# A change to a kernel

A Trainium2 kernel in raw Bass. Each change is traced through the code before it is run; then its result is given, and at the end why.

## The inputs

From the reference program:

~~~python
kernel_name = 'mk_flamingo_gated_d1_seqx_r8_53bad9'
~~~

The reference program's inputs, by name, type and shape:

~~~text
x: float32 [8, 128, 512]
ctx_4096: float32 [8, 128, 512]
mask_BxSxS2_bk0: bool [8, 128, 128]
g_xattn: float32 [1]
g_ffn: float32 [1]
L0_xattn_position_bias: float32 [32, 128, 128]
L0_xattn_ln_weight: float32 [512]
L0_xattn_w_q: float32 [4096, 512]
L0_xattn_w_k: float32 [4096, 512]
L0_xattn_w_v: float32 [4096, 512]
L0_xattn_w_out: float32 [512, 4096]
L0_ffn_lora_A: float32 [8, 16, 512]
L0_ffn_lora_B: float32 [8, 512, 16]
L0_ffn_W: float32 [512, 512]
L0_ffn_bias: float32 [512]
L0_ffn_lora_weights: float32 [8]
~~~

## The kernel

This version passes the check below.

~~~python
import concourse.bass as bass
from concourse import mybir
from contextlib import ExitStack
FP32 = mybir.dt.float32
FP32R = mybir.dt.float32r
U8 = mybir.dt.uint8
ALU = mybir.AluOpType
ACT = mybir.ActivationFunctionType
AX = mybir.AxisListType
B, S, D = 8, 128, 512
H, DH = 32, 128
P = 128
NC = D // P
HB = B // 2
HT = HB * S
PAIRS = H // 2
N_LORA, RANK = 8, 16
EPS = 1e-5
SQ = 32
NSQ = S // SQ
OWN = HB - 1
WARM_UP = 18
LORA_SCALE = 2.0
MASKED = 1e30
def gated_block(nc, x, ctx_t, mask, g_xattn, g_ffn, bias, ln_w, wq, wk, wv, wo,
                lora_a, lora_bt, w_t, ffn_bias, lora_w, out):
    stack = ExitStack()
    with stack:
        def sb(name, shape, dt=FP32):
            return stack.enter_context(nc.sbuf_tensor(name, shape, dt))
        def ps(name):
            return stack.enter_context(nc.psum_tensor(name, [P, 512], FP32))
        def sem(name):
            return stack.enter_context(nc.semaphore(name))
        x_tok = sb("x_tok", [P, B, D])
        acc = sb("acc", [P, B, D])
        xn_hi = sb("xn_hi", [P, NC, B * S], FP32R)
        xn_lo = sb("xn_lo", [P, NC, B * S], FP32R)
        cx_hi = sb("cx_hi", [P, NC, B * S], FP32R)
        cx_lo = sb("cx_lo", [P, NC, B * S], FP32R)
        wqk_stage = sb("wqk_stage", [P, 2, 2, D])
        wqk_hi = sb("wqk_hi", [P, 2, 2, D], FP32R)
        wqk_lo = sb("wqk_lo", [P, 2, 2, D], FP32R)
        wv_stage = sb("wv_stage", [P, NC, 2 * DH])
        wv_hi = sb("wv_hi", [P, NC, 2 * DH], FP32R)
        wv_lo = sb("wv_lo", [P, NC, 2 * DH], FP32R)
        wo_stage = sb("wo_stage", [P, 2, D])
        wo_hi = sb("wo_hi", [P, 2, D], FP32R)
        wo_lo = sb("wo_lo", [P, 2, D], FP32R)
        q_t = sb("q_t", [P, HT])
        k_t = sb("k_t", [P, HT])
        v_tok = sb("v_tok", [P, 2, HB, 2 * DH])
        at_hi = sb("at_hi", [P, 2, HT], FP32R)
        at_lo = sb("at_lo", [P, 2, HT], FP32R)
        scores = sb("scores", [P, HT])
        prob = sb("prob", [P, HT])
        prob_t = sb("prob_t", [P, HT])
        prob_dram = nc.dram_tensor("prob_scratch", (2, P, HT), FP32).ap()
        bias_stage = sb("bias_stage", [P, 2, S])
        bias_mask = sb("bias_mask", [P, 2, HB, S])
        mask_u8 = sb("mask_u8", [P, B, S], U8)
        mask_add = sb("mask_add", [P, B, S])
        row_used = sb("row_used", [P, B])
        row_best = sb("row_best", [P, B])
        neg_max_t = sb("neg_max_t", [P, HB])
        row_sum = sb("row_sum", [P, HB])
        row_inv = sb("row_inv", [P, HB])
        ident = sb("ident", [P, P])
        neg_half = sb("neg_half", [P, 2, HB])
        ln_w_b = sb("ln_w_b", [P, D])
        ffn_bias_b = sb("ffn_bias_b", [P, D])
        bn = sb("bn", [P, B, 6])
        mean_var = sb("mean_var", [P, B, 2])
        norm_in = sb("norm_in", [P, 2, B])
        norm_out = sb("norm_out", [P, 2, B])
        norm_v = sb("norm_v", [P, 2, B])
        gate_in = sb("gate_in", [P, 2])
        gate = sb("gate", [P, 2])
        lora_w_col = sb("lora_w_col", [P, 1])
        lora_a_sb = sb("lora_a_sb", [P, D])
        lora_b_sb = sb("lora_b_sb", [P, D])
        wf_hi = sb("wf_hi", [P, NC, D], FP32R)
        wf_lo = sb("wf_lo", [P, NC, D], FP32R)
        wf = wqk_stage[:, :, :, :].rearrange("p a b n -> p (a b) n")
        scores_b, prob_b = (t[:, :].rearrange("p (b n) -> p b n", b=HB) for t in (scores, prob))
        ve, rms_in, rstd, rms = norm_in[:, 0, :], norm_in[:, 1, :], norm_out[:, 0, :], norm_out[:, 1, :]
        ve_inv, neg_mean = norm_v[:, 0, :], norm_v[:, 1, :]
        ps_s, ps_q, ps_k, ps_t, ps_pv, ps_z = (ps(n) for n in ("ps_s", "ps_q", "ps_k", "ps_t", "ps_pv", "ps_z"))
        ps_x = [ps("ps_x0"), ps("ps_x1")]
        ps_f = [ps_q, ps_k]
        x_in = [sem(f"x_in{t}") for t in range(B)]
        cx_first_in = [sem(f"cx_first_in{c}") for c in range(NC)]
        cx_second_in, first_k_in = sem("cx_second_in"), sem("first_k_in")
        wqk_in = [sem(f"wqk_in{j}") for j in range(2)]
        wv_in, wo_in, bias_in, mask_in = sem("wv_in"), sem("wo_in"), sem("bias_in"), sem("mask_in")
        gate_ld, ln_w_in, lora_in, wf_in = sem("gate_ld"), sem("ln_w_in"), sem("lora_in"), sem("wf_in")
        out_stored = sem("out_stored")
        cx_hi_done, cx_first_split = sem("cx_hi_done"), sem("cx_first_split")
        cx_second_split, cx_second_rest = sem("cx_second_split"), sem("cx_second_rest")
        first_k_hi, first_k_split, first_v_rest = sem("first_k_hi"), sem("first_k_split"), sem("first_v_rest")
        wqk_hi_done = [sem(f"wqk_hi_done{j}") for j in range(2)]
        wqk_split = [sem(f"wqk_split{j}") for j in range(2)]
        wv_hi_done, wv_split, wo_hi_done, wo_split = (sem(n) for n in ("wv_hi_done", "wv_split", "wo_hi_done", "wo_split"))
        consts = sem("consts")
        norm_in_ready, norm_out_ready = sem("norm_in_ready"), sem("norm_out_ready")
        rstd_ready, y_done, xs_done = (sem(n) for n in ("rstd_ready", "y_done", "xs_done"))
        own_y_done = sem("own_y_done")
        z_turned, z_hi_done, z_split = sem("z_turned"), sem("z_hi_done"), sem("z_split")
        pool_step, vec_step = sem("pool_step"), sem("vec_step")
        q_done, q_copied, k_done, k_copied = (sem(n) for n in ("q_done", "q_copied", "k_done", "k_copied"))
        s_done, bm_ready, s_biased, neg_max, exp_done, row_inv_done, row_scale, p_norm, p_turned, p_sent = (
            sem(n) for n in ("s_done", "bm_ready", "s_biased", "neg_max", "exp_done", "row_inv_done", "row_scale", "p_norm", "p_turned", "p_sent"))
        pt_in, pv_done, at_hi_done, at_split = (sem(n) for n in ("pt_in", "pv_done", "at_hi_done", "at_split"))
        v_done, v_copied = sem("v_done"), sem("v_copied")
        o_done, o_added = sem("o_done"), sem("o_added")
        gate_ready, mask_ready, used_ready = sem("gate_ready"), sem("mask_ready"), sem("used_ready")
        lora_scaled, m_done, m_added, m_hi_done, m_split = (sem(n) for n in ("lora_scaled", "m_done", "m_added", "m_hi_done", "m_split"))
        x_gated = sem("x_gated")
        bias_gated, x2_done, z_normed, x2_biased, f_done, f_out = (
            sem(n) for n in ("bias_gated", "x2_done", "z_normed", "x2_biased", "f_done", "f_out"))
        block = stack.enter_context(nc.Block())
        def as_f32(ap):
            return ap.bitcast(FP32)
        ctx_stage = [v_tok[:, :, :, :].rearrange("p s b n -> p (s b n)").rearrange("p (c n) -> p c n", c=NC),
                     acc[:, HB:B, :]]
        xs = [lora_a_sb[:, :], lora_b_sb[:, :], scores[:, :], prob[:, :]] + [lora_a_sb[:, :], lora_b_sb[:, :]] * 2
        def turned(n):
            if n < HB:
                return (ps_z, ps_pv, ps_s, ps_t)[n]
            return ps_z if n % 2 == 0 else ps_t
        def tokens(t):
            return slice(t * S, (t + 1) * S)
        def half(s):
            return slice(s * HT, (s + 1) * HT)
        @block.sync
        def _(sp):
            def load_wqk(p, j):
                sp.dma_start(wqk_stage[:, j, 0, :], wq[2 * p + j]).then_inc(wqk_in[j], 16)
                sp.dma_start(wqk_stage[:, j, 1, :], wk[2 * p + j]).then_inc(wqk_in[j], 16)
            sp.dma_start(ctx_stage[0][:, 0, :], ctx_t[0, :, 0, :]).then_inc(cx_first_in[0], 16)
            sp.dma_start(wqk_stage[:, 0, 1, :], wk[0]).then_inc(first_k_in, 16)
            for c in range(1, NC):
                sp.dma_start(ctx_stage[0][:, c, :], ctx_t[0, :, c, :]).then_inc(cx_first_in[c], 16)
            sp.dma_start(wv_stage[:, :, :], wv[0]).then_inc(wv_in, 16)
            for t in range(HB):
                sp.dma_start(x_tok[:, t, :], x[t]).then_inc(x_in[t], 16)
            load_wqk(0, 1)
            sp.dma_start(ln_w_b[:, :], ln_w.partition_broadcast(P)).then_inc(ln_w_in, 16)
            sp.dma_start(wqk_stage[:, 0, 0, :], wq[0]).then_inc(wqk_in[0], 16)
            for t in range(HB, B):
                sp.dma_start(x_tok[:, t, :], x[t]).then_inc(x_in[t], 16)
            sp.dma_start(mask_u8[:, :, :], mask).then_inc(mask_in, 16)
            sp.dma_start(bias_stage[:, :, :], bias[0]).then_inc(bias_in, 16)
            sp.dma_start(ctx_stage[1], ctx_t[1]).then_inc(cx_second_in, 16)
            sp.dma_start(wo_stage[:, :, :], wo[0]).then_inc(wo_in, 16)
            sp.dma_start(gate_in[:, 0:1], g_xattn.partition_broadcast(P)).then_inc(gate_ld, 16)
            sp.dma_start(gate_in[:, 1:2], g_ffn.partition_broadcast(P)).then_inc(gate_ld, 16)
            sp.dma_start(ffn_bias_b[:, :], ffn_bias.partition_broadcast(P)).then_inc(gate_ld, 16)
            def move_probs(p, k):
                u = 4 * p + k
                sp.wait_ge(p_turned, u + 1)
                sp.dma_start(prob_dram[k % 2], prob[:, :]).then_inc(p_sent, 16)
                sp.wait_ge(p_sent, 16 * (u + 1))
                if not (isinstance(u, int) and u == 0):
                    sp.wait_ge(pv_done, u)
                for j in range(NSQ):
                    sp.dma_start(prob_t[j * SQ:(j + 1) * SQ, :].rearrange("a (i r) -> a i r", i=NSQ),
                                 prob_dram[k % 2, :, j * P:(j + 1) * P].rearrange("(i a) r -> a i r", a=SQ)).then_inc(pt_in, 16)
            def prefetch(p, k):
                if k == 0:
                    sp.wait_ge(wqk_split[0], p + 1)
                    load_wqk(p + 1, 0)
                if k == 1:
                    sp.wait_ge(wqk_split[1], p + 1)
                    load_wqk(p + 1, 1)
                    sp.wait_ge(wv_split, p + 1)
                    sp.dma_start(wv_stage[:, :, :], wv[p + 1]).then_inc(wv_in, 16)
                if k == 2:
                    sp.wait_ge(bm_ready, 4 * p + 4)
                    sp.dma_start(bias_stage[:, :, :], bias[p + 1]).then_inc(bias_in, 16)
                if k == 3:
                    sp.wait_ge(wo_split, p + 1)
                    sp.dma_start(wo_stage[:, :, :], wo[p + 1]).then_inc(wo_in, 16)
            sp.wait_ge(first_v_rest, 1)
            for k in range(4):
                move_probs(0, k)
                prefetch(0, k)
            sp.wait_ge(z_turned, B)
            sp.dma_start(lora_a_sb[:, :], lora_a).then_inc(lora_in, 16)
            sp.dma_start(lora_b_sb[:, :], lora_bt).then_inc(lora_in, 16)
            sp.dma_start(lora_w_col[:, :], lora_w).then_inc(lora_in, 16)
            with sp.Fori(1, PAIRS - 1) as p:
                for k in range(4):
                    move_probs(p, k)
                    prefetch(p, k)
            for j in range(2):
                sp.wait_ge(wqk_split[j], PAIRS)
            sp.dma_start(wf, w_t).then_inc(wf_in, 16)
            for k in range(4):
                move_probs(PAIRS - 1, k)
            for t in range(B):
                sp.wait_ge(f_out, t + 1)
                sp.dma_start(out[t], acc[:, t, :]).then_inc(out_stored, 16)
            sp.wait_ge(out_stored, 16 * B)
        @block.gpsimd
        def _(pool):
            step = [0]
            def link(ins):
                step[0] += 1
                ins.then_inc(pool_step, 1)
                pool.wait_ge(pool_step, step[0])
            g = nc.gpsimd
            link(g.memset(ident[:, :], 0.0))
            link(g.affine_select(out=ident[:, :], in_=ident[:, :], compare_op=ALU.not_equal, fill=1.0,
                                 base=0, pattern=[[-1, P]], channel_multiplier=1))
            g.memset(neg_half[:, :, :], -0.5).then_inc(consts, 1)
            pool.wait_ge(consts, 1)
            def norm_scales(s):
                h = slice(s * HB, (s + 1) * HB)
                pool.wait_ge(norm_in_ready, s + 1)
                g.tensor_tensor(out=norm_out[:, :, h], in0=norm_in[:, :, h], in1=neg_half[:, :, :],
                                op=ALU.pow).then_inc(norm_out_ready, 1)
            def bias_and_mask(p, k):
                s, j = k // 2, k % 2
                if k == 0:
                    pool.wait_ge(bias_in, 16 * (p + 1))
                if not (isinstance(p, int) and 4 * p + k < 2):
                    pool.wait_ge(s_biased, 4 * p + k - 1)
                g.tensor_tensor(out=bias_mask[:, j, :, :],
                                in0=bias_stage[:, j, :].unsqueeze(1).to_broadcast([P, HB, S]),
                                in1=mask_add[:, s * HB:(s + 1) * HB, :], op=ALU.add).then_inc(bm_ready, 1)
            pool.wait_ge(wv_hi_done, 1)
            g.tensor_tensor(out=wv_lo[:, NC // 2:, :], in0=wv_stage[:, NC // 2:, :],
                            in1=as_f32(wv_hi[:, NC // 2:, :]), op=ALU.subtract).then_inc(first_v_rest, 1)
            norm_scales(0)
            pool.wait_ge(rstd_ready, 1)
            g.tensor_scalar(acc[:, OWN, :], x_tok[:, OWN, :], rstd[:, OWN:OWN + 1], neg_mean[:, OWN:OWN + 1],
                            ALU.mult, ALU.add).then_inc(own_y_done, 1)
            pool.wait_ge(wqk_hi_done[0], 1)
            g.tensor_tensor(out=wqk_lo[:, 0, 0, :], in0=wqk_stage[:, 0, 0, :],
                            in1=as_f32(wqk_hi[:, 0, 0, :]), op=ALU.subtract).then_inc(wqk_split[0], 1)
            pool.wait_ge(mask_in, 16)
            g.tensor_scalar(mask_add[:, :, :], mask_u8[:, :, :], MASKED, -MASKED, ALU.mult, ALU.add).then_inc(mask_ready, 1)
            pool.wait_ge(mask_ready, 1)
            bias_and_mask(0, 0)
            for c in range(NC // 2):
                pool.wait_ge(cx_hi_done, NC + c + 1)
                g.tensor_tensor(out=cx_lo[:, c, half(1)], in0=ctx_stage[1][:, c, :],
                                in1=as_f32(cx_hi[:, c, half(1)]), op=ALU.subtract).then_inc(cx_second_split, 1)
            norm_scales(1)
            for k in range(1, 4):
                bias_and_mask(0, k)
            with pool.Fori(1, PAIRS - 1) as p:
                for k in range(4):
                    bias_and_mask(p, k)
            pool.wait_ge(lora_in, 48)
            g.tensor_scalar(lora_b_sb[:, :], lora_b_sb[:, :], lora_w_col[:, 0:1], LORA_SCALE,
                            ALU.mult, ALU.mult).then_inc(lora_scaled, 1)
            pool.wait_ge(gate_ready, 1)
            g.tensor_scalar(ffn_bias_b[:, :], ffn_bias_b[:, :], gate[:, 1:2], 1.0,
                            ALU.mult, ALU.mult).then_inc(bias_gated, 1)
            pool.wait_ge(bias_gated, 1)
            for k in range(4):
                bias_and_mask(PAIRS - 1, k)
            def x2_scale(t):
                pool.wait_ge(x2_done, t + 1)
                link(g.tensor_scalar(ve[:, t:t + 1], mean_var[:, t, 1:2], EPS, None, ALU.add))
                link(g.tensor_tensor(out=rstd[:, t:t + 1], in0=ve[:, t:t + 1], in1=neg_half[:, 0, 0:1], op=ALU.pow))
                g.tensor_scalar(neg_mean[:, t:t + 1], mean_var[:, t, 0:1], rstd[:, t:t + 1], -1.0,
                                ALU.mult, ALU.mult).then_inc(rstd_ready, 1)
            def x2_bias(t):
                pool.wait_ge(z_normed, t + 1)
                g.tensor_tensor(out=x_tok[:, t, :], in0=x_tok[:, t, :], in1=ffn_bias_b[:, :],
                                op=ALU.add).then_inc(x2_biased, 1)
            for s in range(2):
                for t in range(s * HB, (s + 1) * HB):
                    x2_scale(t)
                for t in range(s * HB, (s + 1) * HB):
                    x2_bias(t)
        @block.tensor
        def _(pe):
            def three(o, l_hi, l_lo, r_hi, r_lo, start, stop):
                nc.tensor.matmul(o, l_hi, r_hi, start=start, stop=False)
                nc.tensor.matmul(o, l_hi, r_lo, start=False, stop=False)
                return nc.tensor.matmul(o, l_lo, r_hi, start=False, stop=stop)
            def project(k, key, arriving=False):
                s, j = k // 2, k % 2
                o, r_hi, r_lo = (ps_k, cx_hi, cx_lo) if key else (ps_q, xn_hi, xn_lo)
                for c in range(NC):
                    if arriving:
                        pe.wait_ge(cx_first_split, c + 1)
                    w = slice(c * DH, (c + 1) * DH)
                    last = three(o[:, :], wqk_hi[:, j, int(key), w], wqk_lo[:, j, int(key), w],
                                 r_hi[:, c, half(s)], r_lo[:, c, half(s)], c == 0, c == NC - 1)
                last.then_inc(k_done if key else q_done, 1)
            def values_bank(s, i):
                for b in (2 * i, 2 * i + 1):
                    o = ps_x[i][:, (b % 2) * 2 * DH:(b % 2 + 1) * 2 * DH]
                    for c in range(NC):
                        last = three(o, cx_hi[:, c, tokens(s * HB + b)], cx_lo[:, c, tokens(s * HB + b)],
                                     wv_hi[:, c, :], wv_lo[:, c, :], c == 0, c == NC - 1)
                last.then_inc(v_done, 1)
            def values(s, added):
                for i in range(2):
                    pe.wait_ge(o_added, added + i)
                    values_bank(s, i)
            def turn(src, n, ready, count):
                pe.wait_ge(ready, count)
                if n >= HB:
                    pe.wait_ge(z_split, n - 1)
                for c in range(NC):
                    last = nc.tensor.transpose(turned(n)[:, c * P:(c + 1) * P], src[:, c * P:(c + 1) * P], ident[:, :])
                last.then_inc(z_turned, 1)
            def out_tile(first, b, wo_pair, units, copied=None):
                if b == 0:
                    pe.wait_ge(wo_split, wo_pair + 1)
                    pe.wait_ge(at_split, units)
                if b < 2 and copied is not None:
                    pe.wait_ge(v_copied, copied)
                else:
                    pe.wait_ge(o_added, first + b - 1)
                for j in range(2):
                    last = three(ps_x[b % 2][:, :], at_hi[:, j, tokens(b)], at_lo[:, j, tokens(b)],
                                 wo_hi[:, j, :], wo_lo[:, j, :], j == 0, j == 1)
                last.then_inc(o_done, 1)
            def score(p, k):
                u = 4 * p + k
                pe.wait_ge(q_copied, u + 1)
                pe.wait_ge(k_copied, u + 1)
                if not (isinstance(u, int) and u == 0):
                    pe.wait_ge(s_biased, u)
                for b in range(HB):
                    last = nc.tensor.matmul(ps_s[:, tokens(b)], q_t[:, tokens(b)], k_t[:, tokens(b)], start=True, stop=True)
                last.then_inc(s_done, 1)
            def attend(p, k):
                u, s, j = 4 * p + k, k % 4 // 2, k % 2
                pe.wait_ge(pt_in, 16 * NSQ * (u + 1))
                if j == 0:
                    pe.wait_ge(v_copied, u + 2)
                if not (isinstance(u, int) and u == 0):
                    pe.wait_ge(at_split, u)
                pt = prob_t[:, :].rearrange("p (i b r) -> p b i r", i=NSQ, b=HB)
                for b in range(HB):
                    last = nc.tensor.matmul(ps_pv[:, tokens(b)], v_tok[:, s, b, j * DH:(j + 1) * DH],
                                            pt[:, b, :, :], start=True, stop=True)
                last.then_inc(pv_done, 1)
            def unit(p, k, first=False, last=False):
                u = 4 * p + k
                out_from = None if k % 2 == 0 else 8 * p - 6 + 2 * k
                score(p, k)
                if out_from is not None:
                    for b in range(2):
                        out_tile(out_from, b, p - (k == 1), u - 1, copied=u + 1)
                nk = (k + 1) % 4
                pe.wait_ge(wqk_split[nk % 2], p + 1 + (k == 3))
                project(nk, False)
                if not (first and k == 0):
                    project(nk, True)
                if out_from is not None:
                    for b in range(2, HB):
                        out_tile(out_from, b, p - (k == 1), u - 1)
                if not (first and k == 0):
                    attend(p, k - 1)
                if first and k == 2:
                    values_bank(1, 1)
                elif k % 2 == 0 and not first and not (last and k == 2):
                    pe.wait_ge(wv_split, p + 1)
                    values(k // 2, 8 * p - 5 + 2 * k)
                if last:
                    for c in ((0, 1), (2,), (3,))[k]:
                        merge(c)
            def merge(c):
                if c == 0:
                    pe.wait_ge(lora_scaled, 1)
                else:
                    pe.wait_ge(m_added, c)
                nc.tensor.matmul(ps_z[:, :], lora_a_sb[:, c * P:(c + 1) * P], lora_b_sb[:, :],
                                 start=True, stop=True).then_inc(m_done, 1)
            def ffn(t):
                pe.wait_ge(z_split, B + t + 1)
                if t == 0:
                    pe.wait_ge(m_split, NC)
                if t >= 2:
                    pe.wait_ge(f_out, t - 1)
                for c in range(NC):
                    last = three(ps_f[t % 2][:, :], xn_hi[:, c, tokens(t)], xn_lo[:, c, tokens(t)],
                                 wf_hi[:, c, :], wf_lo[:, c, :], c == 0, c == NC - 1)
                last.then_inc(f_done, 1)
            def turn_x(t):
                turn(xs[t], t, xs_done, t + 1)
            pe.wait_ge(consts, 1)
            for _ in range(WARM_UP):
                nc.tensor.matmul(ps_s[:, :P], ident[:, :], ident[:, :], start=True, stop=True)
            pe.wait_ge(first_k_split, 1)
            project(0, True, arriving=True)
            pe.wait_ge(wv_split, 1)
            pe.wait_ge(first_v_rest, 1)
            values_bank(0, 0)
            values_bank(0, 1)
            pe.wait_ge(wqk_split[1], 1)
            pe.wait_ge(k_copied, 1)
            project(1, True)
            for t in range(HB):
                turn_x(t)
            pe.wait_ge(wqk_split[0], 1)
            pe.wait_ge(z_split, HB)
            project(0, False)
            unit(0, 0, first=True)
            pe.wait_ge(cx_second_split, NC // 2)
            pe.wait_ge(cx_second_rest, NC // 2)
            pe.wait_ge(v_copied, 1)
            values_bank(1, 0)
            turn_x(4)
            turn_x(5)
            score(0, 1)
            turn_x(6)
            turn_x(7)
            project(2, True)
            pe.wait_ge(z_split, B)
            project(2, False)
            attend(0, 0)
            for k in range(2, 4):
                unit(0, k, first=True)
            with pe.Fori(1, PAIRS - 1) as p:
                for k in range(4):
                    unit(p, k)
            p = PAIRS - 1
            for k in range(3):
                unit(p, k, last=True)
            def turn_z(t):
                turn(acc[:, t, :], B + t, z_normed, t + 1)
            score(p, 3)
            for b in range(HB):
                out_tile(8 * p, b, p, 4 * p + 2)
            values(1, 8 * p + 3)
            turn_z(0)
            turn_z(1)
            attend(p, 2)
            ffn(0)
            turn_z(2)
            attend(p, 3)
            ffn(1)
            turn_z(3)
            for b in range(HB):
                out_tile(8 * p + 4, b, p, 4 * p + 4, copied=4 * p + 4)
            for t in range(2, B):
                ffn(t)
                if t + 2 < B:
                    turn_z(t + 2)
        @block.scalar
        def _(act):
            a = nc.scalar
            def z_hi(n):
                act.wait_ge(z_turned, n + 1)
                a.copy(xn_hi[:, :, tokens(n % B)], turned(n)[:, :].rearrange("p (c n) -> p c n", c=NC)).then_inc(z_hi_done, 1)
            def copy_q(u):
                act.wait_ge(q_done, u + 1)
                if not (isinstance(u, int) and u == 0):
                    act.wait_ge(s_done, u)
                a.copy(q_t[:, :], ps_q[:, :]).then_inc(q_copied, 1)
            def copy_k(u):
                act.wait_ge(k_done, u + 1)
                if not (isinstance(u, int) and u == 0):
                    act.wait_ge(s_done, u)
                a.copy(k_t[:, :], ps_k[:, :]).then_inc(k_copied, 1)
            def copy_v_bank(blocks, s, i):
                act.wait_ge(v_done, 2 * blocks + i + 1)
                a.copy(v_tok[:, s, 2 * i:2 * i + 2, :].rearrange("p b n -> p (b n)"), ps_x[i][:, :]).then_inc(v_copied, 1)
            def copy_v(blocks, s):
                for i in range(2):
                    copy_v_bank(blocks, s, i)
            def attended_hi(u, j):
                act.wait_ge(pv_done, u + 1)
                a.copy(at_hi[:, j, :], ps_pv[:, :]).then_inc(at_hi_done, 1)
            def exps(u):
                act.wait_ge(neg_max, u + 1)
                if not (isinstance(u, int) and u == 0):
                    act.wait_ge(p_sent, 16 * u)
                for b in range(HB):
                    last = a.activation(prob[:, tokens(b)], scores[:, tokens(b)], ACT.Exp, bias=neg_max_t[:, b:b + 1],
                                        scale=1.0, accum_out=row_sum[:, b:b + 1])
                last.then_inc(exp_done, 1)
            def hi_wqk(n, j, used):
                act.wait_ge(wqk_in[j], 32 * n - 16 * (j == 0))
                if used is not None:
                    act.wait_ge(k_done, used)
                a.copy(wqk_hi[:, j, :, :], wqk_stage[:, j, :, :]).then_inc(wqk_hi_done[j], 1)
            def hi_wv(n, used):
                act.wait_ge(wv_in, 16 * n)
                if used is not None:
                    act.wait_ge(v_done, used)
                a.copy(wv_hi[:, :, :], wv_stage[:, :, :]).then_inc(wv_hi_done, 1)
            def hi_wo(n, used):
                act.wait_ge(wo_in, 16 * n)
                if used is not None:
                    act.wait_ge(o_done, used)
                a.copy(wo_hi[:, :, :], wo_stage[:, :, :]).then_inc(wo_hi_done, 1)
            def hi_cx(s, c):
                act.wait_ge(cx_second_in if s else cx_first_in[c], 16)
                a.copy(cx_hi[:, c, half(s)], ctx_stage[s][:, c, :]).then_inc(cx_hi_done, 1)
            def layer_norm(t):
                a.activation(acc[:, t, :], x_tok[:, t, :], ACT.Identity, bias=neg_mean[:, t:t + 1],
                             scale=rstd[:, t:t + 1]).then_inc(y_done, 1)
            def weights_hi(p, k, first):
                if k == 2:
                    hi_wo(p + 1, None if first else 8 * p)
                    hi_wqk(p + 2, 0, 4 * p + 3)
                if k == 3:
                    hi_wqk(p + 2, 1, 4 * p + 4)
                    hi_wv(p + 2, 4 * p + 4)
            def unit(p, k, first=False, last=False):
                u = 4 * p + k
                if k % 2 == 0:
                    attended_hi(u - 2, 0)
                exps(u)
                if last and k == 2:
                    hi_wo(p + 1, 8 * p)
                if not last:
                    weights_hi(p, k, first)
                copy_q(u + 1)
                copy_k(u + 1)
                if k % 2 == 0:
                    attended_hi(u - 1, 1)
                    if first:
                        copy_v_bank(1, 1, 1)
                    elif not (last and k == 2):
                        copy_v(2 * p + k // 2, k // 2)
                if last:
                    for c in ((0, 1), (2,), ())[k]:
                        merged_hi(c)
            def merged_hi(c):
                act.wait_ge(m_added, c + 1)
                a.copy(wf_hi[:, c, :], wf[:, c, :]).then_inc(m_hi_done, 1)
            hi_cx(0, 0)
            act.wait_ge(first_k_in, 16)
            a.copy(wqk_hi[:, 0, 1, :], wqk_stage[:, 0, 1, :]).then_inc(first_k_hi, 1)
            for c in range(1, NC):
                hi_cx(0, c)
            hi_wv(1, None)
            copy_k(0)
            hi_wqk(1, 1, None)
            act.wait_ge(wqk_in[0], 16)
            a.copy(wqk_hi[:, 0, 0, :], wqk_stage[:, 0, 0, :]).then_inc(wqk_hi_done[0], 1)
            act.wait_ge(rstd_ready, 1)
            for t in range(OWN):
                layer_norm(t)
            for t in range(HB):
                z_hi(t)
            copy_v(0, 0)
            for c in range(NC):
                hi_cx(1, c)
            copy_q(0)
            def second_norm(t):
                c = t - HB
                act.wait_ge(*((cx_second_split, c + 1) if c < NC // 2 else (cx_second_rest, c - NC // 2 + 1)))
                layer_norm(t)
            act.wait_ge(rstd_ready, 2)
            second_norm(4)
            second_norm(5)
            exps(0)
            copy_q(1)
            second_norm(6)
            second_norm(7)
            copy_k(1)
            act.wait_ge(gate_ld, 48)
            a.activation(gate[:, :], gate_in[:, :], ACT.Tanh).then_inc(gate_ready, 1)
            z_hi(4)
            z_hi(5)
            copy_v_bank(1, 1, 0)
            z_hi(6)
            z_hi(7)
            for k in range(1, 4):
                unit(0, k, first=True)
            with act.Fori(1, PAIRS - 1) as p:
                for k in range(4):
                    unit(p, k)
            p = PAIRS - 1
            for k in range(3):
                unit(p, k, last=True)
            def norm_z(t):
                act.wait_ge(rstd_ready, 2 + t + 1)
                a.activation(acc[:, t, :], x_tok[:, t, :], ACT.Identity, bias=neg_mean[:, t:t + 1],
                             scale=rstd[:, t:t + 1]).then_inc(z_normed, 1)
            u = 4 * p + 3
            exps(u)
            merged_hi(3)
            norm_z(0)
            norm_z(1)
            copy_v_bank(2 * p + 1, 1, 0)
            copy_v_bank(2 * p + 1, 1, 1)
            norm_z(2)
            z_hi(B)
            z_hi(B + 1)
            norm_z(3)
            attended_hi(u - 1, 0)
            z_hi(B + 2)
            attended_hi(u, 1)
            z_hi(B + 3)
            norm_z(4)
            norm_z(5)
            z_hi(B + 4)
            norm_z(6)
            z_hi(B + 5)
            norm_z(7)
            z_hi(B + 6)
            z_hi(B + 7)
        @block.vector
        def _(dve):
            v = nc.vector
            step = [0]
            def link(ins):
                step[0] += 1
                ins.then_inc(vec_step, 1)
                dve.wait_ge(vec_step, step[0])
            def stats(t):
                link(v.bn_stats(bn[:, t, :], x_tok[:, t, :]))
                return v.bn_aggr(mean_var[:, t, :], bn[:, t, :])
            def z_lo(n):
                dve.wait_ge(z_hi_done, n + 1)
                o = xn_lo[:, :, tokens(n % B)]
                v.tensor_tensor(o, turned(n)[:, :].rearrange("p (c n) -> p c n", c=NC),
                                as_f32(xn_hi[:, :, tokens(n % B)]), ALU.subtract).then_inc(z_split, 1)
            def scale_x(t):
                if t == OWN:
                    dve.wait_ge(own_y_done, 1)
                else:
                    dve.wait_ge(y_done, t + (t < OWN))
                if t == 0:
                    dve.wait_ge(ln_w_in, 16)
                if t >= HB:
                    dve.wait_ge(z_turned, max(t - 1, HB))
                v.scalar_tensor_tensor(out=xs[t], in0=acc[:, t, :], scalar=rms[:, t:t + 1],
                                       in1=ln_w_b[:, :], op0=ALU.mult, op1=ALU.mult).then_inc(xs_done, 1)
            def lo(hi_done, n, out_lo, whole, hi, done):
                dve.wait_ge(hi_done, n)
                v.tensor_tensor(out_lo, whole, as_f32(hi), ALU.subtract).then_inc(done, 1)
            def lo_wqk(n, j):
                lo(wqk_hi_done[j], n, wqk_lo[:, j, :, :], wqk_stage[:, j, :, :], wqk_hi[:, j, :, :], wqk_split[j])
            def lo_wv(n):
                lo(wv_hi_done, n, wv_lo[:, :, :], wv_stage[:, :, :], wv_hi[:, :, :], wv_split)
            def lo_wo(n):
                lo(wo_hi_done, n, wo_lo[:, :, :], wo_stage[:, :, :], wo_hi[:, :, :], wo_split)
            def attended_lo(u, j):
                lo(at_hi_done, u + 1, at_lo[:, j, :], ps_pv[:, :], at_hi[:, j, :], at_split)
            def softmax_in(u, j):
                dve.wait_ge(s_done, u + 1)
                dve.wait_ge(bm_ready, u + 1)
                if not (isinstance(u, int) and u == 0):
                    dve.wait_ge(exp_done, u)
                    dve.wait_ge(p_turned, u)
                v.tensor_tensor(scores_b, ps_s[:, :].rearrange("p (b n) -> p b n", b=HB),
                                bias_mask[:, j, :, :], ALU.add).then_inc(s_biased, 1)
                dve.wait_ge(s_biased, u + 1)
                v.tensor_reduce(neg_max_t[:, :], scores_b, AX.X, ALU.max, negate=True).then_inc(neg_max, 1)
            def softmax_out(u, s):
                dve.wait_ge(exp_done, u + 1)
                v.reciprocal(row_inv[:, :], row_sum[:, :]).then_inc(row_inv_done, 1)
                dve.wait_ge(row_inv_done, u + 1)
                v.tensor_tensor(row_inv[:, :], row_inv[:, :], row_used[:, s * HB:(s + 1) * HB], ALU.mult).then_inc(row_scale, 1)
                dve.wait_ge(row_scale, u + 1)
                v.tensor_tensor(scores[:, :].rearrange("p (j b r) -> p b j r", j=NSQ, b=HB),
                                prob[:, :].rearrange("p (b j r) -> p b j r", j=NSQ, b=HB),
                                row_inv[:, :].unsqueeze(2).unsqueeze(3).to_broadcast([P, HB, NSQ, SQ]),
                                ALU.mult).then_inc(p_norm, 1)
                dve.wait_ge(p_norm, u + 1)
                v.transpose(prob[:, :], scores[:, :]).then_inc(p_turned, 1)
            def add_out(done, s, b):
                dve.wait_ge(o_done, done + 1)
                t = s * HB + b
                v.tensor_tensor(acc[:, t, :], ps_x[b % 2][:, :], acc[:, t, :], ALU.add).then_inc(o_added, 1)
            def unit(p, k, first=False, last=False):
                u, s, j = 4 * p + k, k // 2, k % 2
                out_from = None if k % 2 == 0 else 8 * p - 6 + 2 * k
                softmax_in(u, j)
                if k % 2 == 0:
                    attended_lo(u - 2, 0)
                if out_from is not None:
                    add_out(out_from, 1 - s, 0)
                softmax_out(u, s)
                if out_from is not None:
                    add_out(out_from + 1, 1 - s, 1)
                if k == 2:
                    lo_wo(p + 1)
                    if not last:
                        lo_wqk(p + 2, 0)
                if k == 3:
                    lo_wqk(p + 2, 1)
                    lo_wv(p + 2)
                if out_from is not None:
                    add_out(out_from + 2, 1 - s, 2)
                    add_out(out_from + 3, 1 - s, 3)
                if k % 2 == 0:
                    attended_lo(u - 1, 1)
                if last and k == 0:
                    merged(0)
                    for t in range(HB):
                        gate_x(t)
                if last and k < 2:
                    merged(k + 1)
            def gate_x(t):
                if t == 0:
                    dve.wait_ge(gate_ready, 1)
                dve.wait_ge(o_added, 8 * PAIRS - 12 + t // HB * HB)
                v.scalar_tensor_tensor(out=x_tok[:, t, :], in0=acc[:, t, :], scalar=gate[:, 0:1],
                                       in1=x_tok[:, t, :], op0=ALU.mult, op1=ALU.add).then_inc(x_gated, 1)
            def merged(c):
                if c == 0:
                    dve.wait_ge(wf_in, 16)
                dve.wait_ge(m_done, c + 1)
                v.tensor_tensor(wf[:, c, :], ps_z[:, :], wf[:, c, :], ALU.add).then_inc(m_added, 1)
                lo(m_hi_done, c + 1, wf_lo[:, c, :], wf[:, c, :], wf_hi[:, c, :], m_split)
            def lo_cx(c):
                lo(cx_hi_done, c + 1, cx_lo[:, c, half(0)], ctx_stage[0][:, c, :], cx_hi[:, c, half(0)], cx_first_split)
            def tile_stats(t):
                dve.wait_ge(x_in[t], 16)
                link(stats(t))
            def half_stats(s):
                h = slice(s * HB, (s + 1) * HB)
                link(v.tensor_scalar(ve[:, h], mean_var[:, h, 1], EPS, None, ALU.add))
                link(v.reciprocal(ve_inv[:, h], ve[:, h]))
                link(v.tensor_tensor(ve_inv[:, h], ve_inv[:, h], mean_var[:, h, 1], ALU.mult))
                v.tensor_scalar(rms_in[:, h], ve_inv[:, h], EPS, None, ALU.add).then_inc(norm_in_ready, 1)
            def neg_means(s):
                h = slice(s * HB, (s + 1) * HB)
                dve.wait_ge(norm_out_ready, s + 1)
                v.scalar_tensor_tensor(out=neg_mean[:, h], in0=mean_var[:, h, 0], scalar=-1.0,
                                       in1=rstd[:, h], op0=ALU.mult, op1=ALU.mult).then_inc(rstd_ready, 1)
            lo_cx(0)
            lo(first_k_hi, 1, wqk_lo[:, 0, 1, :], wqk_stage[:, 0, 1, :], wqk_hi[:, 0, 1, :], first_k_split)
            for c in range(1, NC):
                lo_cx(c)
            lo(wv_hi_done, 1, wv_lo[:, :NC // 2, :], wv_stage[:, :NC // 2, :], wv_hi[:, :NC // 2, :], wv_split)
            for t in range(HB):
                tile_stats(t)
            half_stats(0)
            lo_wqk(1, 1)
            tile_stats(4)
            neg_means(0)
            tile_stats(5)
            for t in range(HB):
                scale_x(t)
            for t in range(HB):
                z_lo(t)
            tile_stats(6)
            tile_stats(7)
            half_stats(1)
            for c in range(NC // 2, NC):
                lo(cx_hi_done, NC + c + 1, cx_lo[:, c, half(1)], ctx_stage[1][:, c, :], cx_hi[:, c, half(1)], cx_second_rest)
            def rows_used():
                dve.wait_ge(mask_ready, 1)
                link(v.tensor_reduce(row_best[:, :], mask_add[:, :, :], AX.X, ALU.max))
                v.tensor_scalar(row_used[:, :], row_best[:, :], -0.5 * MASKED, None, ALU.is_ge).then_inc(used_ready, 1)
                dve.wait_ge(used_ready, 1)
            neg_means(1)
            softmax_in(0, 0)
            rows_used()
            scale_x(4)
            scale_x(5)
            softmax_out(0, 0)
            z_lo(4)
            scale_x(6)
            z_lo(5)
            scale_x(7)
            softmax_in(1, 1)
            z_lo(6)
            z_lo(7)
            softmax_out(1, 0)
            for k in range(2, 4):
                unit(0, k, first=True)
            with dve.Fori(1, PAIRS - 1) as p:
                for k in range(4):
                    unit(p, k)
            p = PAIRS - 1
            for k in range(3):
                unit(p, k, last=True)
            def gate_out(t):
                dve.wait_ge(x_gated, t + 1)
                dve.wait_ge(o_done, 8 * PAIRS - 8 + t + 1)
                v.scalar_tensor_tensor(out=x_tok[:, t, :], in0=ps_x[t % 2][:, :], scalar=gate[:, 0:1],
                                       in1=x_tok[:, t, :], op0=ALU.mult, op1=ALU.add).then_inc(o_added, 1)
            def x2_stats(t):
                dve.wait_ge(o_added, 8 * PAIRS - 8 + t + 1)
                stats(t).then_inc(x2_done, 1)
            def result(t):
                dve.wait_ge(f_done, t + 1)
                dve.wait_ge(x2_biased, t + 1)
                v.scalar_tensor_tensor(out=acc[:, t, :], in0=ps_f[t % 2][:, :], scalar=gate[:, 1:2],
                                       in1=x_tok[:, t, :], op0=ALU.mult, op1=ALU.add).then_inc(f_out, 1)
            u = 4 * p + 3
            softmax_in(u, 1)
            gate_out(0)
            gate_out(1)
            gate_out(2)
            softmax_out(u, 1)
            gate_out(3)
            merged(3)
            for t in range(HB):
                x2_stats(t)
            for t in range(HB, B):
                gate_x(t)
            z_lo(B)
            z_lo(B + 1)
            attended_lo(u - 1, 0)
            z_lo(B + 2)
            result(0)
            attended_lo(u, 1)
            z_lo(B + 3)
            gate_out(4)
            x2_stats(4)
            result(1)
            for t in range(5, B):
                gate_out(t)
                x2_stats(t)
            for t in range(4, B):
                z_lo(B + t)
                result(t - 2)
            result(B - 2)
            result(B - 1)
def kernel(x, ctx_4096, mask_BxSxS2_bk0, g_xattn, g_ffn, L0_xattn_position_bias, L0_xattn_ln_weight,
           L0_xattn_w_q, L0_xattn_w_k, L0_xattn_w_v, L0_xattn_w_out, L0_ffn_lora_A, L0_ffn_lora_B,
           L0_ffn_W, L0_ffn_bias, L0_ffn_lora_weights):
    import numpy as np
    import concourse.bacc as bacc
    from concourse.bass_utils import run_bass_kernel_spmd
    def laid(a, shape, axes, to):
        return np.ascontiguousarray(np.asarray(a).reshape(shape).transpose(axes).reshape(to))
    arrays = {
        "x": np.ascontiguousarray(x),
        "ctx_t": laid(ctx_4096, (2, HT, NC, P), (0, 3, 2, 1), (2, P, NC, HT)),
        "mask": np.ascontiguousarray(np.asarray(mask_BxSxS2_bk0).transpose(1, 0, 2)),
        "g_xattn": np.ascontiguousarray(g_xattn),
        "g_ffn": np.ascontiguousarray(g_ffn),
        "bias": laid(L0_xattn_position_bias, (PAIRS, 2, S, S), (0, 2, 1, 3), (PAIRS, S, 2, S)),
        "ln_w": np.ascontiguousarray(L0_xattn_ln_weight),
        "wq": laid(L0_xattn_w_q, (H, DH, NC, P), (0, 3, 2, 1), (H, P, NC * DH)),
        "wk": laid(L0_xattn_w_k, (H, DH, NC, P), (0, 3, 2, 1), (H, P, NC * DH)),
        "wv": laid(L0_xattn_w_v, (PAIRS, 2 * DH, NC, P), (0, 3, 2, 1), (PAIRS, P, NC, 2 * DH)),
        "wo": laid(L0_xattn_w_out, (D, PAIRS, 2, DH), (1, 3, 2, 0), (PAIRS, DH, 2, D)),
        "lora_a": laid(L0_ffn_lora_A, (N_LORA * RANK, D), (0, 1), (N_LORA * RANK, D)),
        "lora_bt": laid(L0_ffn_lora_B, (N_LORA, D, RANK), (0, 2, 1), (N_LORA * RANK, D)),
        "w_t": laid(L0_ffn_W, (D, NC, P), (2, 1, 0), (P, NC, D)),
        "ffn_bias": np.ascontiguousarray(L0_ffn_bias),
        "lora_w": np.repeat(np.asarray(L0_ffn_lora_weights), RANK).reshape(P, 1),
    }
    nc = bacc.Bacc("TRN2", target_bir_lowering=False, num_devices=1)
    args = [nc.dram_tensor(f"{name}_dram", a.shape, mybir.dt.from_np(a.dtype), kind="ExternalInput").ap()
            for name, a in arrays.items()]
    out = nc.dram_tensor("out_dram", (B, S, D), FP32, kind="ExternalOutput").ap()
    gated_block(nc, *args, out)
    r = run_bass_kernel_spmd(nc, [{f"{name}_dram": a for name, a in arrays.items()}], core_ids=[0])
    return r.results[0]["out_dram"]
~~~

## The check

Each version is built for the chip and then run in the instruction-level simulator with its race detector on. The run must end, and the outputs must be finite and agree with the reference within bounds. A version can fail by a data race, a semaphore race, a deadlock, NaN or inf, wrong values, a read of memory that it has not written, or a refusal by the build. The simulator fills memory that was never written with NaN and refuses most reads of bytes that still belong to an earlier tile.

## Change 1, to the kernel above

~~~diff
--- before.py
+++ after.py
@@ -127,7 +127,7 @@
         def turned(n):
             if n < HB:
                 return (ps_z, ps_pv, ps_s, ps_t)[n]
-            return ps_z if n % 2 == 0 else ps_t
+            return ps_z if (n + n // B) % 2 == 0 else ps_t
         def tokens(t):
             return slice(t * S, (t + 1) * S)
         def half(s):
@@ -361,14 +361,15 @@
                         out_tile(out_from, b, p - (k == 1), u - 1)
                 if not (first and k == 0):
                     attend(p, k - 1)
+                if last and k == 0:
+                    merge(0)
                 if first and k == 2:
                     values_bank(1, 1)
                 elif k % 2 == 0 and not first and not (last and k == 2):
                     pe.wait_ge(wv_split, p + 1)
                     values(k // 2, 8 * p - 5 + 2 * k)
                 if last:
-                    for c in ((0, 1), (2,), (3,))[k]:
-                        merge(c)
+                    merge(k + 1)
             def merge(c):
                 if c == 0:
                     pe.wait_ge(lora_scaled, 1)
@@ -428,6 +429,8 @@
             for k in range(3):
                 unit(p, k, last=True)
             def turn_z(t):
+                if t == 1:
+                    pe.wait_ge(m_added, NC)
                 turn(acc[:, t, :], B + t, z_normed, t + 1)
             score(p, 3)
             for b in range(HB):
@@ -521,13 +524,14 @@
                 copy_k(u + 1)
                 if k % 2 == 0:
                     attended_hi(u - 1, 1)
+                    if last and k == 0:
+                        merged_hi(0)
                     if first:
                         copy_v_bank(1, 1, 1)
                     elif not (last and k == 2):
                         copy_v(2 * p + k // 2, k // 2)
-                if last:
-                    for c in ((0, 1), (2,), ())[k]:
-                        merged_hi(c)
+                if last and k < 2:
+                    merged_hi(k + 1)
             def merged_hi(c):
                 act.wait_ge(m_added, c + 1)
                 a.copy(wf_hi[:, c, :], wf[:, c, :]).then_inc(m_hi_done, 1)
@@ -583,10 +587,10 @@
                              scale=rstd[:, t:t + 1]).then_inc(z_normed, 1)
             u = 4 * p + 3
             exps(u)
-            merged_hi(3)
             norm_z(0)
             norm_z(1)
             copy_v_bank(2 * p + 1, 1, 0)
+            merged_hi(3)
             copy_v_bank(2 * p + 1, 1, 1)
             norm_z(2)
             z_hi(B)
@@ -792,10 +796,11 @@
             gate_out(1)
             gate_out(2)
             softmax_out(u, 1)
+            x2_stats(0)
             gate_out(3)
+            for t in range(1, HB):
+                x2_stats(t)
             merged(3)
-            for t in range(HB):
-                x2_stats(t)
             for t in range(HB, B):
                 gate_x(t)
             z_lo(B)
~~~

### Trace

1. The diff, hunk by hunk.
 - `turned(n)`: for n >= 8 the parity flips, so turn 8 goes to `ps_t`, 9 to `ps_z`, and so on; n = 4..7 unchanged.
 - PE `unit`: `merge(0)` moves ahead of `values(...)` in the last pair's k = 0; the others become `merge(k + 1)`. Touches `ps_z`, `m_done`.
 - PE `turn_z`: at t = 1 a new wait, `m_added` >= 4.
 - ACT `unit`: `merged_hi(0)` moves before `copy_v`; the others are `merged_hi(k + 1)` for k < 2. Touches `wf_hi`, `m_hi_done`.
 - ACT tail: `merged_hi(3)` moves behind `norm_z(0)`, `norm_z(1)` and the first V bank copy.
 - DVE tail: `x2_stats(0)` before `gate_out(3)`, `x2_stats(1..3)` before `merged(3)`.

2. Banks of the turns. n = 4,5,6,7 use z,t,z,t; n = 8,9,10,11,..,15 use t,z,t,z,..,z. `turn` waits `z_split` >= n-1, which normally covers the user two turns back. At n = 8 that gives only 7, yet the last user of `ps_t` is turn 7, released at 8. Is `ps_t` overwritten while `z_lo(7)` reads it? PE executed `pe.wait_ge(z_split, B)` before `project(2, False)`, long before, so 8 has been met. For n = 10, 9 is awaited, which is `z_lo(8)` on `ps_t`; for n = 11, 10 is `z_lo(9)` on `ps_z`; n = 15 waits 14, `z_lo(13)` on `ps_z`. Reader helpers `z_hi` and `z_lo` call the same `turned(n)`, so they follow the flip.

3. `ps_z` between merges and turn 9. Merge 3 writes it and DVE `merged(3)` reads it, incrementing `m_added` to 4. Turn 8 no longer touches it. Turn 9 is preceded by `pe.wait_ge(m_added, NC)`, NC = 4, so the read has completed. Merge 0 writes `ps_z` after turn 6's reader (`z_split` 8 already awaited); merge c waits `m_added` >= c. Order on this bank is complete.

4. Merge counts. PE's last pair: k = 0 issues merge 0, values, merge 1; k = 1 merge 2; k = 2 merge 3. DVE: `merged(0)`, gates, `merged(1)` at k = 0; `merged(2)` at k = 1; `merged(3)` in the tail. ACT: hi 0, V copies, hi 1; hi 2; hi 3 in the tail. Every stream keeps the order 0,1,2,3, and each chunk's increments match.

5. Can k = 0 lock up? With p = 15, u = 60. PE reaches merge 0 after `attend(15,-1)`, whose `at_split` >= 59 comes from DVE `attended_lo(58, 0)`, earlier in DVE's unit. Merge 0 needs `lora_scaled`, given by Pool before its last bias work. DVE passes `attended_lo(59,1)` with ACT's `attended_hi(59,1)`, which precedes `merged_hi(0)`. DVE `merged(0)` needs `wf_in`; SP issues that load after both `wqk_split` reach 16, both from p = 14's k = 2 and 3. Then `m_added` = 1 frees ACT, `m_hi_done` = 1 frees DVE. PE meanwhile runs `values(0, 115)`, waiting `o_added` 115 and 116: p = 0 gave 4 and p = 1..14 gave 8 each, 116 in all. Merge 1 waits `m_added` 1, present. ACT's V copies need `v_done` from those values, then hi 1 waits `m_added` 2. DVE's `gate_x` needs 116, also present. No cycle.

6. Tail on DVE, u = 63. Before it `o_added` is 120 (k = 1 added four). `gate_out(0..2)` bring 121, 122, 123. `x2_stats(0)` waits 120+0+1 = 121, so `x_tok[0]` is written before `bn_stats` reads it. `link` keeps its own increasing `vec_step` count outside any loop, and program order fixes the numbers. `gate_out(3)` needs `o_done` 124; PE `out_tile` b = 3 waits `o_added` 122, available. So `o_added` reaches 124, and `x2_stats(1..3)` wait 122, 123, 124. `merged(3)` then needs `m_done` 4: merge 3 in PE's k = 2 unit waited only `m_added` 3, from k = 1.

7. Does ACT's later `merged_hi(3)` close a loop? ACT's order: `exps(63)`, `norm_z(0)` (`rstd_ready` 3), `norm_z(1)` (4), V bank copy (`v_done` 63), hi 3. Pool gives the two rstd values from `x2_done` 1 and 2, both now ahead of `merged(3)`; Pool reaches them once `bias_and_mask(15,3)` sees `s_biased` 62. `v_done` 63 comes from PE `values(1, 123)`, whose waits of 123 and 124 are met by DVE gates. PE reaches it without a turn. So DVE issues `merged(3)`'s add, `m_added` = 4, ACT copies, `m_hi_done` = 4, DVE finishes with `m_split` = 4.

8. PE's new wait: `turn_z(1)` stops for `m_added` 4. DVE's road to that add uses nothing PE issues after `values`; `turn_z(0)` before it needs only `z_normed` 1 and `z_split` 7. Then `attend(15,2)` wants `v_copied` 64, whose copy follows hi 3 on ACT, free by step 7. `pt_in` for u = 62 rests on SP and `p_turned` 63; for 63 on `pv_done` 63. ACT's `z_hi(8)`, `z_hi(9)` follow turns 9 and 10 by count (`z_turned` 9 and 10), both issued before `attend`. Then DVE's `z_lo(8)`, `z_lo(9)` release turn 10 and 11. It drains.

9. Data whose order came through the old early `merged(3)`. Pool overwrites `ve`, `rstd`, `neg_mean` columns 0..3 earlier now. Their readers, among them ACT `layer_norm` and DVE `neg_means`, finished before `exp_done` 64, which DVE awaited in `softmax_out` before `x2_done` 1. `norm_z(0)` writes `acc[0]`; DVE `gate_x(0)` read it earlier in DVE order, and `x2_done`, then `rstd_ready`, carries this to ACT. Pool's `x2_bias(0)` writes `x_tok[0]` after `z_normed` 1, hence after stats and norm. `wf_hi`/`wf_lo` readers: `ffn(0)` waits `m_split` 4, after all hi copies. Closed.

10. `xn_hi` tokens 0 is overwritten by `z_hi(8)` after `z_turned` 9, which is past PE's last `project(3, ...)` in program order; the Trainium skill (TensorE: Matmul & The Clock Gate) says matmuls complete in program order. `ffn(0)` into `ps_q` awaits `z_split` 9, beyond ACT's last `copy_q`. No new dtype, shape or operand appears.

11. Forecast: the riskiest new access is turn 9 into `ps_z` after the last merge, closed by `pe.wait_ge(m_added, NC)`; turn 8 into `ps_t` is closed by the earlier `pe.wait_ge(z_split, B)`. No cycle, stale read or changed arithmetic was found, so a pass is expected.

Verdict before the run: it passes the check (chance of passing: 93 in 100).

### Result

The version passed the check.

## Why change 1 passed

A near version failed with a data race:

~~~text
PsumBankConflict: PSUM bank conflict (core 0): DVE READ(ps_z) and the earlier PE WRITE(ps_z) both use PSUM bank 5, partitions 0-31, and nothing orders them: the earlier instruction is PE instruction #4378 and engine DVE is only synchronized with PE instructions through #4326.
Prior Instruction I-1442 :  PE Matmult out=[dt.float32@ps_z_set+384:[[512, 128], [1, 128]]] in=[dt.float32@ident_set:[[128, 128], [1, 128]], dt.float32@acc_set+384:[[4096, 128], [1, 128]]] start_tensor_calc=True stop_tensor_calc=True is_transpose=True tile_size=(128, 128) tile_position=(0, 0)  update:S[z_turned]++1
[cut]
~~~

From that version to this one:

~~~diff
--- before.py
+++ after.py
@@ -128,5 +128,5 @@
             if n < HB:
                 return (ps_z, ps_pv, ps_s, ps_t)[n]
-            return ps_z if n % 2 == 0 else ps_t
+            return ps_z if (n + n // B) % 2 == 0 else ps_t
         def tokens(t):
             return slice(t * S, (t + 1) * S)
@@ -430,4 +430,6 @@
                 unit(p, k, last=True)
             def turn_z(t):
+                if t == 1:
+                    pe.wait_ge(m_added, NC)
                 turn(acc[:, t, :], B + t, z_normed, t + 1)
             score(p, 3)
~~~

The easiest place to break is `ps_z` in the tail. Merge 3 leaves its product there, and `merged(3)` reads it with `v.tensor_tensor(wf[:, c, :], ps_z[:, :], wf[:, c, :], ALU.add).then_inc(m_added, 1)`.

In the kernel before the change, that add stood ahead of every tail `x2_stats`, and ACT's `merged_hi(3)`, which waits `m_added` 4, stood ahead of `norm_z(0)`. Both the chain `x2_done`, `rstd_ready`, `z_normed` and ACT's own order therefore held back turn 8, which wrote `ps_z`. The change puts `x2_stats(0)` to `x2_stats(3)` before the add and `merged_hi(3)` behind `norm_z(0)`, so `z_normed` 1 no longer implies that the bank was read.

Two edits replace that order. `(n + n // B) % 2` sends turn 8 to `ps_t`, whose last reader `z_lo(7)` is covered by `pe.wait_ge(z_split, B)`. Turn 9 is the first tail turn on `ps_z`, and `pe.wait_ge(m_added, NC)` holds it until the fourth add has completed.

The near version lacks both edits. Its message names a PE transpose from `acc_set+384` that updates `z_turned`. With a row of 4096, that is the last chunk of `acc[:, 0, :]`, so turn 8. The unordered DVE read of `ps_z` is likely the add in `merged(3)`, since the DVE instruction is not printed. The rule, two engines on one PSUM bank and quadrant must be ordered, comes from the message and from the Trainium skill (PSUM — Partial Sum Buffer).

On a chip. No chip run of this version is shown, and a pass in the simulator leaves that open.

The trace in hindsight. The forecast was right. Step 3 decided it, with step 2 for turn 8 on `ps_t`; step 7 settles that the later `merged_hi(3)` closes no loop.

Step 8 holds, but its "turns 9 and 10 by count" are the ninth and tenth turns: `z_hi(8)` waits `z_turned` 9 and `z_hi(9)` waits 10, which turns 8 and 9 in the numbering of the other steps supply. Turn 10 in that numbering comes only after `attend(p, 2)` and `ffn(0)`.

The recounts hold: `o_added` 116, 120 and 124, `v_done` 63, `v_copied` 64, and `s_biased` 62. The result settles, for the simulator, the doubts about a cycle around the new wait. No step rested on left-out lines.

The trace did not say that the old order on `ps_z` ran through `merged(3)` standing before `x2_stats(0)`, and through `merged_hi(3)` standing before `norm_z(0)`.

To carry over. When statistics or another producer move ahead of a PSUM read, check whether a later writer of that bank was ordered only through the old position, and find the wait or bank change that now orders it.
